# A change to a kernel

A Trainium2 kernel in raw Bass. Each change is traced through the code before it is run; then its result is given, and at the end why.

## The inputs

From the reference program:

~~~python
kernel_name = 'mk_prb_d1_jaxref_r8_455eb1'
~~~

The reference program's inputs, by name, type and shape:

~~~text
L0_attn_hidden_states: float32 [1, 1024, 512]
L0_attn_in_proj_w: float32 [18560, 512]
L0_attn_conv_w: float32 [10240, 1, 4]
L0_attn_conv_b: float32 [10240]
L0_attn_dt_bias: float32 [128]
L0_attn_A_log: float32 [128]
L0_attn_D: float32 [128]
L0_attn_norm_w: float32 [8192]
L0_attn_out_proj_w: float32 [512, 8192]
L0_ffn_c1_w: float32 [16, 512]
L0_ffn_c2_w: float32 [1792, 16]
L0_ffn_w1: float32 [1792, 512]
L0_ffn_w2t: float32 [1792, 512]
~~~

## The kernel

This version passes the check below. Parts that the changes do not touch are left out, as marked.

~~~python
from contextlib import ExitStack
import concourse.bass as bass
from concourse import mybir
F32 = mybir.dt.float32
BF16 = mybir.dt.bfloat16
F32R = mybir.dt.float32r
ALU = mybir.AluOpType
ACT = mybir.ActivationFunctionType
AX = mybir.AxisListType
P = 128
L = 1024
HID = 512
KT = HID // P
NH = 128
HD = 64
DIN = NH * HD
G = 8
N = 128
CW = 4
HG = NH // G
GC = HG * HD
XT = GC // P
WT = XT + 2
HALVES = 2
TH = L // HALVES
CH = TH // P
NT = L // P
# ... lines 28 to 31 left out
RANK = 16
FT = INTER // P
# ... lines 34 to 39 stand in the diff
SLOTS = CH + 2
TURN_TILES = [([], [])] * (SLOTS - 1) + [([], list(range(WT)))]
TURN_LOADS = [[]] * (SLOTS - 1) + [list(range(AHEAD, WT + AHEAD))]
def bc(ap, axis, shape):
    return ap.unsqueeze(axis).broadcast_to(shape)
def build(nc, hidden, wz, wx, wdt, cw, cb, dt_bias, a_log, d_skip, norm_w, wout, c1, c2, w1, w2, out):
    sets = ExitStack()
    with sets:
        def sb(ctx, name, shape, dt=F32):
            return ctx.enter_context(nc.sbuf_tensor(name, shape, dt))
        def pb(ctx, name, shape, dt=F32):
# ... lines 51 to 59 stand in the diff
        halo_dram = nc.dram_tensor("halo_scratch", [G, P, WT * (CW - 1)], F32, kind="Internal").ap()
        acc = sb(sets, "acc", [P, CH, HID])
        xnp = sb(sets, "xnp", [P, 2, KT, TH], F32R)
        ident = sb(sets, "ident", [P, P])
        upper = sb(sets, "upper", [P, 2, P])
        epsc = sb(sets, "epsc", [P, 1])
        wxs = sb(sets, "wxs", [P, 2, KT, P])
# ... lines 67 to 77 stand in the diff
        xnz = sb(ctx, "xnz", [P, KT, TH])
        xn1 = sb(ctx, "xn1", [P, KT, TH])
# ... lines 80 to 96 left out
        v = sb(ctx, "v", [P, NT, NH])
        av = sb(ctx, "av", [P, NT, NH])
        dt = sb(ctx, "dt", [P, NT, NH])
        cs = sb(ctx, "cs", [P, NT, NH])
# ... lines 101 to 107 stand in the diff
        s_late = sem("p_late")
        s_const = sem("p_const")
# ... lines 110 to 121 left out
        s_csT = sem("p_csT")
# ... lines 123 to 130 left out
        s_htc = sem("p_htc")
        s_o = sem("p_o")
# ... lines 133 to 138 stand in the diff
        def normed(t):
            return (xnz if t < CH else xn1)[:, :, (t % CH) * P:(t % CH + 1) * P]
        block = ctx.enter_context(nc.Block())
        @block.sync
        def _(sp):
# ... lines 144 to 146 left out
            sp.dma_start(dtb[:], bc(dt_bias, 0, [P, NH])).then_inc(s_w["dt"], 16)
            sp.dma_start(aneg[:], bc(a_log, 0, [P, NH])).then_inc(s_w["dt"], 16)
# ... lines 149 to 153 left out
            for t in range(2):
                sp.dma_start(wxs[:, t], wx[t]).then_inc(d_wx[t], 16)
# ... lines 156 to 173 stand in the diff
            pool.memset(ident[:], 0.0).then_inc(s_pool, 1)
            pool.memset(upper[:], 1.0).then_inc(s_pool, 1)
            pool.memset(epsc[:], EPS).then_inc(s_const, 1)
            pool.wait_ge(s_pool, 2)
            pool.affine_select(out=ident[:], in_=ident[:], compare_op=ALU.not_equal, fill=1.0, base=0,
                               pattern=[[-1, P]], channel_multiplier=1).then_inc(s_const, 1)
            pool.affine_select(out=upper[:, 0, :], in_=upper[:, 0, :], compare_op=ALU.is_ge, fill=0.0, base=0,
                               pattern=[[1, P]], channel_multiplier=-1).then_inc(s_const, 1)
            pool.iota(ramp[:], pattern=[[-1, BLK]], base=BLK, channel_multiplier=0,
# ... lines 183 to 188 stand in the diff
            act.wait_ge(s_bn, 2 * NT)
            act.activation(rstd[:], mv[:, :, 1], ACT.Sqrt, bias=epsc[:, 0:1]).then_inc(s_std, 1)
            for t in range(NT):
                act.wait_ge(s_xt, t + 1)
                act.activation(normed(t),
                               banks[t % 2][:, 0:HID].rearrange("p (k c) -> p k c", k=KT),
                               ACT.Copy).then_inc(s_xnT, 1)
            act.activation(xnp[:, 0], xnz[:], ACT.Copy).then_inc(s_part, 1)
# ... lines 197 to 202 left out
            for half in range(2):
                act.wait_ge(s_r, half + 1)
                act.activation(tT[:, half * 512:(half + 1) * 512], banks[3][0:RANK, half * 512:(half + 1) * 512],
                               ACT.Copy).then_inc(s_rc, 1)
            for half in range(HALVES):
                act.wait_ge(s_csm, NT + half + 1)
                act.activation(csT[:, half * CH:(half + 1) * CH, :],
                               banks[1][:, half * 512:(half + 1) * 512].rearrange("p (t c) -> p t c", t=CH),
                               ACT.Copy).then_inc(s_csT, 1)
            def tables(half):
# ... lines 213 to 219 stand in the diff
                                   ACT.Exp).then_inc(s_tab, 1)
            tables(0)
            for t in range(NT):
# ... lines 223 to 232 left out
        def _(dve):
# ... lines 234 to 277 left out
            for t in range(NT):
                dve.wait_ge(s_csm, t + 1)
                dve.tensor_copy(cs[:, t, :], banks[t % 2][:, 0:P]).then_inc(s_cs, 1)
                dve.tensor_copy(tot[:, t, :], banks[t % 2][:, P:2 * P]).then_inc(s_cs, 1)
                dve.wait_ge(s_cs, 3 * t + 2)
                dve.tensor_tensor(av[:, t, :], tot[:, t, :], cs[:, t, :], ALU.subtract).then_inc(s_cs, 1)
            dve.wait_ge(s_cs, 3 * NT)
            dve.tensor_scalar(av[:], av[:], 0.0, None, ALU.min).then_inc(s_cs, 1)
            def tables(half):
# ... lines 287 to 297 stand in the diff
            for t in range(NT):
# ... lines 299 to 334 left out
        def _(pe):
# ... lines 336 to 394 left out
            for t in range(NT):
# ... lines 396 to 403 left out
                for n, b in enumerate((1, 0)):
                    pe.wait_ge(s_htc, 2 * t + n + 1)
                    if t + 1 < NT:
                        gate(t + 1, b)
                    pe.wait_ge(s_w["w2b" if b else "w2a"], 16)
                    for f in range(7 * b, 7 * b + 7):
                        last = pe.matmul(banks[2][:, 0:HID], hmT[:, f, :], w2s[:, f, :],
# ... lines 411 to 417 stand in the diff
        stage = sb(ctx, "stage", [P, GC])
# ... lines 419 to 421 left out
        raw = sb(ctx, "raw", [P, 2, CW - 1 + TH])
        conv = sb(ctx, "conv", [P, 2, TH])
        cws = sb(ctx, "cws", [P, 2, WT, CW])
# ... lines 425 to 433 stand in the diff
        xdt = sb(ctx, "xdt", [P, GC])
# ... lines 435 to 439 left out
        gb = sb(ctx, "gb", [P, 2, 2, P])
# ... lines 441 to 443 left out
        d_tab = [sem(f"d_tab{p}") for p in range(2)]
# ... lines 445 to 447 left out
        d_cs = [sem(f"d_cs{b}") for b in range(2)]
# ... lines 449 to 451 left out
        w_hi, w_lo = sem("w_hi"), sem("w_lo")
        d_out, d_acc_in = sem("d_out"), sem("d_acc_in")
        tile_mm, tile_raw, tile_tap, tile_conv, tile_silu = (
            sem(x) for x in ("tile_mm", "tile_raw", "tile_tap", "tile_conv", "tile_silu"))
        conv_step = sem("conv_step")
        g_mm, z_mm, xt_mm, yd_mm, st_mm, yo_mm, yt_mm, o_mm = (
# ... lines 458 to 465 stand in the diff
        passed = sem("passed")
        tileb = banks[0]
        zb, xb, yb = banks[1], banks[2], banks[3]
        def done(count, k):
            return count + (k + 1 + CREDIT)
# ... lines 471 to 474 left out
        def units(eng, body, first_tiles):
            if first_tiles:
                for t in range(WT):
                    first_tiles(t)
            for half in range(HALVES):
                with eng.Fori(0, G // 2 - 1) as i:
                    for p in range(2):
                        body(half, i, p, half)
                for p in range(2):
                    body(half, G // 2 - 1, p, half if p == 0 else half + 1)
        def counts(eng, half, i, p):
            pair = i + half * (G // 2)
            if not isinstance(pair, int):
                pair = eng.snap(pair)
            u = pair * 2 + p
            return pair, u, pair * (2 * CH) + p * CH, pair * (2 * WT) + (p + 1) * WT
        block = ctx.enter_context(nc.Block())
        def group_of_next(half, i, p):
            g = i * 2 + p + 1
            return g % G if isinstance(g, int) else g
# ... lines 495 to 500 stand in the diff
                if isinstance(row, int):
                    row %= G * WT
                sp.wait_ge(w_lo, done(w0, t - 2))
                sp.dma_start(wxs[:, w % 2], wx[row]).then_inc(d_wx[w % 2], 16)
            def load_conv(g, par, nhalf, w0):
                sp.wait_ge(tile_conv, done(w0, -1))
                sp.dma_start(cws[:, par], cw[g]).then_inc(d_cw[par], 16)
                sp.dma_start(cbs[:, par], cb[g]).then_inc(d_cw[par], 16)
                if nhalf == 1:
# ... lines 510 to 523 stand in the diff
                sp.dma_start(stage[:], wz[g, :, k]).then_inc(d_wz, 16)
            def leave(half, q0, c):
# ... lines 526 to 528 left out
                if half == 0:
                    sp.wait_ge(d_out, 16 * (c + 1))
                    sp.dma_start(acc[:, c, :], rest_dram[:, c * HID:(c + 1) * HID]).then_inc(d_acc_in, 16)
            load_conv(0, 0, 0, 0)
            load_conv(1, 1, 0, 0)
            load_tab(0, 0, 0)
            for c in range(2):
                load_cs(0, 0, 0, c)
            for t in range(2, WT + AHEAD):
                load_tile(0, 0, 0, t)
                if WT - 2 <= t < WT - 2 + KT:
                    load_gate(0, 0, t - (WT - 2))
            def body(half, i, p, nhalf):
                pair, u, q0, w0 = counts(sp, half, i, p)
                g = i * 2 + p
                ng = group_of_next(half, i, p)
                more = nhalf < HALVES
                tiles, loads = plan(half, nhalf)
                for s in range(SLOTS):
                    if 1 <= s < CH - 1:
                        load_cs(q0, half, g, s + 1)
                    if s == 0:
                        sp.wait_ge(o_mm, done(q0, -1))
                        sp.dma_start(wos[:], wout[g]).then_inc(d_wo, 16)
                        sp.dma_start(nws[:], norm_w[g]).then_inc(d_wo, 16)
                        if half == 1:
                            sp.wait_ge(st_up, done(q0, -1))
                            sp.dma_start(state[:, 0], state_dram[g]).then_inc(d_state_in, 16)
                    if s == 0 and half == 0:
                        sp.wait_ge(tile_tap, done(w0, -1))
                        sp.dma_start(halo_dram[g], halo[:, p].rearrange("p t c -> p (t c)")).then_inc(d_halo_out, 16)
                    if s == 1:
# ... lines 561 to 565 left out
                        elif after < HALVES * G:
                            load_conv(after % G, p, after // G, w0)
                    if s == 2 and more:
                        sp.wait_ge(o_acc, done(q0, -1))
                        load_tab(ng, 1 - p, nhalf)
                    if s == CH - 1 and more:
                        load_cs(q0 + CH, nhalf, ng, 0)
                    if s == CH and more:
                        load_cs(q0 + CH, nhalf, ng, 1)
                    turn = more and nhalf != half
                    pieces = {CH - 1: (0,), CH: (1, 2), CH + 1: (3,)}
                    if turn:
                        pieces = {CH: (0, 1), CH + 1: (2, 3)}
# ... lines 579 to 593 left out
                    if s == CH + 1 and half == 0:
                        sp.wait_ge(st_up, done(q0, CH - 1))
                        sp.dma_start(state_dram[g], state[:, 0]).then_inc(d_state_out, 16)
# ... lines 597 to 600 left out
            units(sp, body, None)
            sp.wait_ge(d_out, 16 * NT)
            sp.wait_ge(d_state_out, 16 * (G + 1))
# ... lines 604 to 611 stand in the diff
                pe.wait_ge(tile_raw, done(w0, t - 2))
                for k in range(KT):
                    for a, b in ((0, 0), (0, 1), (1, 0)):
                        last = pe.matmul(tileb[:, (w % 2) * 512:(w % 2) * 512 + TH], wxp[:, w % 2, a, k, :],
# ... lines 616 to 622 stand in the diff
                    if nhalf < HALVES:
                        for t in ts:
                            project(w0, 1 - p, t)
                tiles, loads = plan(half, nhalf)
                for s in range(SLOTS):
                    if s < CH:
# ... lines 629 to 636 stand in the diff
                        project_next(tiles[s][0])
                    if s >= 2:
# ... lines 639 to 641 left out
                        pe.wait_ge(x_tok, done(q0, min(s - 1, CH - 1)))
# ... lines 643 to 669 left out
                    if 1 <= s <= CH:
# ... lines 671 to 685 left out
                        if c == 0:
                            if half == 0:
                                pe.wait_ge(st_zero, u + 1)
                            else:
                                pe.wait_ge(d_state_in, (u + (1 - G)) * 16)
                        else:
                            pe.wait_ge(st_up, done(q0, c - 1))
                        if s == 1:
                            pe.wait_ge(z_gate, done(q0, 0))
                        else:
                            pe.wait_ge(o_acc, done(q0, s - 2))
                        for b in range(2):
# ... lines 698 to 703 stand in the diff
                        else:
                            pe.wait_ge(yT_cp, done(q0, -1))
                            pe.wait_ge(tile_silu, done(w0, -1))
                        for k in range(XT):
# ... lines 708 to 713 stand in the diff
                        else:
                            pe.wait_ge(o_acc, done(q0, -1))
                            pe.wait_ge(wz_lo, (u + 1) * KT)
                        for b in range(2):
                            for k in range(KT):
                                for m, x in ((0, 0), (0, 1), (1, 0)):
                                    last = pe.matmul(zb[:, b * 512:(b + 1) * 512], xnp[:, m, k, tok],
# ... lines 721 to 730 stand in the diff
                w = par * WT + t
                act.wait_ge(tile_mm, done(w0, t))
                act.wait_ge(tile_conv, done(w0, t - 2))
                act.wait_ge(tile_tap, done(w0, t - 2))
                act.activation(raw[:, w % 2, CW - 1:], tileb[:, (w % 2) * 512:(w % 2) * 512 + TH],
                               ACT.Copy).then_inc(tile_raw, 1)
# ... lines 737 to 741 left out
            def silu_tile(w0, q0, par, t):
                w = par * WT + t
                act.wait_ge(tile_conv, done(w0, t))
                if q0 is not None:
                    act.wait_ge(yo_mm, done(q0, -1))
                act.activation(xT[par][:, t, :], conv[:, w % 2, :], ACT.Silu).then_inc(tile_silu, 1)
            def split_gate(n, z0, k):
                act.wait_ge(d_wz, (n + (k + 1)) * 16)
# ... lines 750 to 758 stand in the diff
                    split(0, 0, 0, 1)
                copy_raw(0, 0, t)
                split(0, 0, 0, t + 2)
                if t:
                    silu_tile(0, None, 0, t - 1)
                if t >= WT - KT:
# ... lines 765 to 771 stand in the diff
                more = nhalf < HALVES
                turn = nhalf == 1 and half == 0
                tiles, loads = plan(half, nhalf)
                for s in range(SLOTS):
# ... lines 776 to 792 left out
                    if more and s >= CH:
                        if turn and s == CH:
                            act.wait_ge(z_mm, done(q0, CH - 1))
                            for n in range(2):
                                act.wait_ge(d_stage, 16 * (n + 1))
                                act.activation(xnp[:, 0, 2 * n:2 * n + 2].rearrange("p k t -> p (k t)"), stage[:],
                                               ACT.Copy).then_inc(xn_hi, 1)
                        if s == CH:
                            split_gate((u + 1) * KT, q0, 0)
# ... lines 802 to 808 stand in the diff
                        act.wait_ge(o_acc, done(q0, c - 4))
                        act.wait_ge(x_lo, done(q0, min(s - 1, CH - 1)))
                        act.activation(xdt[:], y[:], ACT.Square, accum_out=ssq[:, c:c + 1]).then_inc(y_sq, 1)
                        act.wait_ge(y_sq, done(q0, c))
                        act.activation(rn[:, c:c + 1], ssq[:, c:c + 1], ACT.Ln, scale=1.0 / GC,
                                       bias=epsc[:, 0:1]).then_inc(rn_step, 1)
                        act.wait_ge(rn_step, q0 + (c + 1))
# ... lines 816 to 828 stand in the diff
                        act.wait_ge(y_sum, done(q0, s - 2))
                        act.activation(xtok[:, s % 2], xb[:], ACT.Copy).then_inc(x_tok, 1)
                    if more and s == CH:
                        split_gate((u + 1) * KT, q0, 1)
                    if more:
                        for t in tiles[s][1]:
                            copy_raw(w0, 1 - p, t)
                            if splits(half, i, p, t):
# ... lines 837 to 844 stand in the diff
                    if s < CH:
                        act.wait_ge(z_mm, done(q0, s))
                        act.wait_ge(y_gate, done(q0, s - 1))
                        act.activation(gates[:], zb[:], ACT.Silu).then_inc(z_gate, 1)
# ... lines 849 to 858 stand in the diff
                w = par * WT + t
                if t == 0:
                    pool.wait_ge(d_cw[par], (pair + 1) * 32)
                    if half == 1:
                        pool.wait_ge(d_halo_in[par], (pair + (1 - G // 2)) * 16)
                pool.wait_ge(tile_raw, done(w0, t))
                pool.wait_ge(tile_silu, done(w0, t - 2))
# ... lines 866 to 868 left out
                else:
                    pool.tensor_copy(raw[:, w % 2, 0:CW - 1], halo[:, par, t, :])
                pool.tensor_scalar(conv[:, w % 2], raw[:, w % 2, CW - 1:], cws[:, par, t, CW - 1:CW],
                                   cbs[:, par, t:t + 1], ALU.mult, ALU.add).then_inc(tile_tap, 1)
            def split(w0, par, t):
# ... lines 874 to 892 stand in the diff
                more = nhalf < HALVES
                tiles, loads = plan(half, nhalf)
                for s in range(SLOTS):
                    if more:
                        for t in tiles[s][0]:
# ... lines 898 to 908 stand in the diff
                        pool.wait_ge(y_dg, done(q0, c))
                        pool.tensor_tensor(y[:], y[:], xtok[:, c % 2], ALU.add).then_inc(y_sum, 1)
                    if more:
# ... lines 912 to 931 left out
                    if s == 1:
                        pool.wait_ge(d_wo, (u + 1) * 32)
                        ready(pool)
                        for k in range(XT):
                            last = pool.tensor_scalar(wos[:, k, :], wos[:, k, :], nws[:, k:k + 1], 1.0,
                                                      ALU.mult, ALU.mult)
                        last.then_inc(wo_norm, 1)
            units(pool, body, first)
# ... lines 940 to 946 stand in the diff
                dve.wait_ge(tile_tap, done(w0, t))
                for k in range(CW - 1):
                    if k:
                        dve.wait_ge(conv_step, w0 * 2 + (2 * t + k))
                    last = dve.scalar_tensor_tensor(out=conv[:, w % 2], in0=raw[:, w % 2, k:k + TH],
                                                    scalar=cws[:, par, t, k:k + 1], in1=conv[:, w % 2],
                                                    op0=ALU.mult, op1=ALU.add)
                    last.then_inc(conv_step if k < CW - 2 else tile_conv, 1)
# ... lines 955 to 963 stand in the diff
                if half == HALVES - 1 and c == CH - 1:
# ... lines 965 to 968 left out
                dve.wait_ge(yo_mm, done(q0, c))
                dve.wait_ge(yt_mm, done(q0, c - 1))
                dve.wait_ge(y_sq, done(q0, c - 1))
# ... lines 972 to 974 left out
            def add_out(q0, half, c):
                if half == 1:
                    dve.wait_ge(d_acc_in, 16 * (c + 1))
                dve.wait_ge(o_mm, done(q0, c))
                dve.wait_ge(y_rn, done(q0, c))
                dve.wait_ge(o_acc, done(q0, c - 1))
                dve.scalar_tensor_tensor(out=acc[:, c, :], in0=zb[:, 0:HID], scalar=rn[:, c:c + 1],
                                         in1=acc[:, c, :], op0=ALU.mult, op1=ALU.add).then_inc(o_acc, 1)
            def first(t):
# ... lines 984 to 991 stand in the diff
                turn = nhalf == 1 and half == 0
                tiles, loads = plan(half, nhalf)
# ... lines 994 to 1000 stand in the diff
                                          upper[:].rearrange("p a c -> p (a c)"), ALU.mult).then_inc(g_cp, 1)
# ... lines 1002 to 1009 stand in the diff
                            dve.wait_ge(st_zero, u + 1)
                        if c == 0 and half == 1:
                            dve.wait_ge(d_state_in, (u + (1 - G)) * 16)
                        dve.wait_ge(st_up, done(q0, c - 1))
                        dve.wait_ge(yo_mm, done(q0, c - 1))
# ... lines 1015 to 1025 left out
                    if 1 <= s <= CH:
                        c = s - 1
                        dve.wait_ge(yd_mm, done(q0, c))
                        dve.wait_ge(x_d, done(q0, c))
                        dve.tensor_tensor(xtok[:, c % 2], yb[:], xtok[:, c % 2], ALU.add).then_inc(y_dg, 1)
                    if s == 1:
                        take_state(q0, half, p, 0)
                    if more and s == 1:
                        for t in tiles[s][0]:
# ... lines 1035 to 1045 stand in the diff
                                dve.wait_ge(xn_hi, n + 1)
                                dve.tensor_tensor(xnp[:, 1, 2 * n:2 * n + 2].rearrange("p k t -> p (k t)"), stage[:],
                                                  xnp[:, 0, 2 * n:2 * n + 2].rearrange("p k t -> p (k t)"),
                                                  ALU.subtract).then_inc(xn_lo, 1)
# ... lines 1050 to 1115 left out
~~~

## The check

Each version is built for the chip and then run in the instruction-level simulator with its race detector on. The run must end, and the outputs must be finite and agree with the reference within bounds. A version can fail by a data race, a semaphore race, a deadlock, NaN or inf, wrong values, a read of memory that it has not written, or a refusal by the build. The simulator fills memory that was never written with NaN and refuses most reads of bytes that still belong to an earlier tile.

## Change 1, to the kernel above

~~~diff
--- before.py
+++ after.py
@@ -34,6 +34,9 @@
 FN = INTER // 4
 TABS = 4
 CREDIT = 4
+PARTS = 3
+TAB = 16 * (2 + PARTS)
+SEG = PARTS * HG
 TILES = [([0], [1]), ([2], [3]), ([4], []), ([], [5]), ([], [6, 7]), ([8], [9])]
 LOADS = [[4, 5], [6, 7], [8], [9], [10, 11], [12, 13]]
 AHEAD = 4
@@ -51,9 +54,8 @@
             return ctx.enter_context(nc.psum_tensor(name, shape, dt))
         def sem(name):
             return sets.enter_context(nc.semaphore(name))
-        cs_dram = nc.dram_tensor("cs_scratch", [NT, NH, P], F32, kind="Internal").ap()
+        cs_dram = nc.dram_tensor("cs_scratch", [PARTS, NH, L], BF16, kind="Internal").ap()
         tab_dram = nc.dram_tensor("tab_scratch", [HALVES, G, P, TABS * CH * HG], F32, kind="Internal").ap()
-        cst_dram = nc.dram_tensor("csj_scratch", [HALVES, G, P, CH * HG], F32, kind="Internal").ap()
         state_dram = nc.dram_tensor("state_scratch", [G, P, GC], F32, kind="Internal").ap()
         xn_dram = nc.dram_tensor("xn_scratch", [2, P, 2 * TH], F32, kind="Internal").ap()
         rest_dram = nc.dram_tensor("rest_scratch", [P, CH * HID], F32, kind="Internal").ap()
@@ -67,11 +69,11 @@
         d_wx = [sem(f"d_wx{b}") for b in range(2)]
         banks = [pb(sets, f"bank{i}", [P, 1024]) for i in range(4)]
         prologue(nc, sb, sem, banks, xn_dram, xnp, acc, ident, upper, epsc, hidden, wdt, dt_bias, a_log, c1, c2, w1, w2,
-                 cs_dram, tab_dram, cst_dram, rest_dram, wx, wxs, d_wx)
+                 cs_dram, tab_dram, rest_dram, wx, wxs, d_wx)
         scan(nc, sb, sem, banks, wxs, d_wx, xn_dram, xnp, acc, ident, upper, epsc, wz, wx, cw, cb, d_skip, norm_w, wout,
-             cs_dram, tab_dram, cst_dram, rest_dram, state_dram, halo_dram, out)
+             cs_dram, tab_dram, rest_dram, state_dram, halo_dram, out)
 def prologue(nc, sb, sem, banks, xn_dram, xnp, acc, ident, upper, epsc, hidden, wdt, dt_bias, a_log, c1, c2, w1, w2,
-             cs_dram, tab_dram, cst_dram, rest_dram, wx, wxs, d_wx):
+             cs_dram, tab_dram, rest_dram, wx, wxs, d_wx):
     TT = G * HG
     with ExitStack() as ctx:
         rest = sb(ctx, "rest", [P, CH, HID])
@@ -101,7 +103,7 @@
         tot = sb(ctx, "tot", [P, NT, NH])
         csT = sb(ctx, "csT", [P, NT, P])
         tabs = sb(ctx, "tabs", [P, G, TABS, CH, HG])
-        csj = sb(ctx, "csj", [P, G, CH, HG])
+        csb = sb(ctx, "csb", [P, PARTS, L], BF16)
         s_hid = [sem(f"p_hid{t}") for t in range(NT)]
         s_w = {k: sem(f"p_w_{k}") for k in ("w1", "w2a", "w2b", "c", "dt")}
         s_spill = sem("p_spill")
@@ -133,6 +135,7 @@
         s_add = sem("p_add")
         s_pool = sem("p_pool")
         s_part = sem("p_part")
+        s_seg = sem("p_seg")
         high = banks[2]
         def residual(t):
             return acc[:, t, :] if t < CH else rest[:, t - CH, :]
@@ -156,18 +159,16 @@
             sp.wait_ge(s_xnT, NT)
             sp.dma_start(xn_dram.rearrange("a p f -> p a f"), xn1[:].rearrange("p (a k) t -> p a (k t)", a=2)
                          ).then_inc(s_late, 16)
-            sp.wait_ge(s_csT, 2)
-            sp.dma_start(cs_dram.rearrange("t h p -> h t p"), csT[:]).then_inc(s_spill, 16)
+            sp.wait_ge(s_seg, 2 * PARTS - 1)
+            sp.dma_start(cs_dram.rearrange("m h t -> h m t"), csb[:]).then_inc(s_spill, 16)
             for half in range(HALVES):
                 sp.wait_ge(s_tab, 5 * (half + 1))
                 sp.dma_start(tab_dram[half].rearrange("g p f -> p g f"),
                              tabs[:].rearrange("p g a c h -> p g (a c h)")).then_inc(s_spill, 16)
-                sp.dma_start(cst_dram[half].rearrange("g p f -> p g f"),
-                             csj[:].rearrange("p g c h -> p g (c h)")).then_inc(s_spill, 16)
-                sp.wait_ge(s_spill, 16 * (1 + 2 * (half + 1)))
+                sp.wait_ge(s_spill, 16 * (1 + (half + 1)))
             sp.wait_ge(s_add, NT)
             sp.dma_start(rest_dram, rest[:].rearrange("p c n -> p (c n)")).then_inc(s_spill, 16)
-            sp.wait_ge(s_spill, 16 * (2 + 2 * HALVES))
+            sp.wait_ge(s_spill, 16 * (2 + HALVES))
             sp.wait_ge(s_late, 16)
         @block.gpsimd
         def _(pool):
@@ -183,6 +184,15 @@
                       allow_small_or_imprecise_dtypes=True).then_inc(s_const, 1)
             pool.wait_ge(s_part, 1)
             pool.tensor_tensor(xnp[:, 1], xnz[:], xnp[:, 0], ALU.subtract).then_inc(s_part, 1)
+            pool.wait_ge(s_csT, 2)
+            flat = csT[:].rearrange("p t c -> p (t c)")
+            for m in range(PARTS):
+                if m:
+                    pool.wait_ge(s_seg, 2 * m)
+                pool.tensor_copy(csb[:, m], flat).then_inc(s_seg, 1)
+                if m < PARTS - 1:
+                    pool.wait_ge(s_seg, 2 * m + 1)
+                    pool.tensor_tensor(flat, flat, csb[:, m], ALU.subtract).then_inc(s_seg, 1)
         @block.scalar
         def _(act):
             act.wait_ge(s_const, 4)
@@ -213,7 +223,7 @@
                 c0, c1_ = half * CH, (half + 1) * CH
                 act.wait_ge(s_cs, 3 * NT + 1)
                 if half:
-                    act.wait_ge(s_spill, 16 * (1 + 2 * half))
+                    act.wait_ge(s_spill, 16 * (1 + half))
                 for k, src in ((1, cs), (2, av), (3, tot)):
                     act.activation(tabs[:, :, k].rearrange("p g c h -> p c g h"),
                                    src[:, c0:c1_, :].rearrange("p c (g h) -> p c g h", g=G),
@@ -287,11 +297,10 @@
                 c0, c1_ = half * CH, (half + 1) * CH
                 dt_half = dt[:, c0:c1_, :].rearrange("p c (g h) -> p c g h", g=G)
                 if half:
-                    dve.wait_ge(s_spill, 16 * (1 + 2 * half))
+                    dve.wait_ge(s_spill, 16 * (1 + half))
                 dve.wait_ge(s_tab, 5 * half + 3)
                 for c in range(CH):
                     dve.tensor_copy(tabs[:, :, 0, c, :], dt_half[:, c])
-                    dve.tensor_copy(csj[:, :, c, :], cs[:, c0 + c, :].rearrange("p (g h) -> p g h", g=G))
                     last = dve.tensor_tensor(tabs[:, :, 2, c, :], tabs[:, :, 2, c, :], dt_half[:, c], ALU.mult)
                 last.then_inc(s_tab, 2)
             dve.wait_ge(s_const, 4)
@@ -411,7 +420,7 @@
                                          start=f == 7, stop=f == 6)
                 last.then_inc(s_o, 1)
 def scan(nc, sb, sem, banks, wxs, d_wx, xn_dram, xnp, acc, ident, upper, epsc, wz, wx, cw, cb, d_skip, norm_w, wout,
-         cs_dram, tab_dram, cst_dram, rest_dram, state_dram, halo_dram, out):
+         cs_dram, tab_dram, rest_dram, state_dram, halo_dram, out):
     with ExitStack() as ctx:
         xT = [sb(ctx, f"xT{p}", [P, WT, TH]) for p in range(2)]
         wxp = sb(ctx, "wxp", [P, 2, 2, KT, P], F32R)
@@ -425,9 +434,10 @@
         cbs = sb(ctx, "cbs", [P, 2, WT])
         halo = sb(ctx, "halo", [P, 2, WT, CW - 1])
         tab = sb(ctx, "tab", [P, 2, TABS, CH, HG])
-        csj = sb(ctx, "csj2", [P, 2, CH, HG])
+        segl = sb(ctx, "segl", [SEG + PARTS, 2, TH], BF16)
+        segr = sb(ctx, "segr", [SEG + PARTS, HG, P], BF16)
         dsk = sb(ctx, "dsk", [P, 2, HG])
-        M = [sb(ctx, f"M{b}", [P, HG, P]) for b in range(2)]
+        M = sb(ctx, "M", [P, HG, P])
         state = sb(ctx, "state", [P, 2, GC])
         xtok = sb(ctx, "xtok", [P, 2, GC])
         Mp = sb(ctx, "Mp", [P, 2, HG, P], BF16)
@@ -458,8 +468,9 @@
             sem(x) for x in ("g_mm", "z_mm", "xt_mm", "yd_mm", "st_mm", "yo_mm", "yt_mm", "o_mm"))
         z_gate, x_tok, m_exp, y_sq, y_rn, yT_cp, rn_step = (
             sem(x) for x in ("z_gate", "x_tok", "m_exp", "y_sq", "y_rn", "yT_cp", "rn_step"))
-        m_sub, x_dec, x_d, y_sum = (sem(x) for x in ("m_sub", "x_dec", "x_d", "y_sum"))
-        m_hi, m_min, m_lo, x_hi, x_lo = (sem(x) for x in ("m_hi", "m_min", "m_lo", "x_hi", "x_lo"))
+        x_dec, x_d, y_sum = (sem(x) for x in ("x_dec", "x_d", "y_sum"))
+        m_hi, m_lo, x_hi, x_lo = (sem(x) for x in ("m_hi", "m_lo", "x_hi", "x_lo"))
+        seg_a, seg_b, m_exp_a, seg_one = (sem(x) for x in ("seg_a", "seg_b", "m_exp_a", "seg_one"))
         g_cp, x_dt, m_mul, st_dec, st_up, y_off, y_dg, y_gate, o_acc = (
             sem(x) for x in ("g_cp", "x_dt", "m_mul", "st_dec", "st_up", "y_off", "y_dg", "y_gate", "o_acc"))
         st_zero, wo_norm, halo_zero = sem("st_zero"), sem("wo_norm"), sem("halo_zero")
@@ -495,6 +506,7 @@
         @block.sync
         def _(sp):
             sp.sem_inc(d_state_out, 16)
+            sp.wait_ge(seg_one, 2 + PARTS)
             def load_tile(w0, par, g, t):
                 w = par * WT + t
                 row = g * WT + t
@@ -510,14 +522,14 @@
                     sp.dma_start(halo[:, par].rearrange("p t c -> p (t c)"), halo_dram[g]).then_inc(d_halo_in[par], 16)
             def load_tab(g, par, half):
                 sp.dma_start(tab[:, par].rearrange("p a c h -> p (a c h)"), tab_dram[half, g]).then_inc(d_tab[par], 16)
-                sp.dma_start(csj[:, par].rearrange("p c h -> p (c h)"), cst_dram[half, g]).then_inc(d_tab[par], 16)
+                for m in range(PARTS):
+                    sp.dma_start(segl[m * HG:(m + 1) * HG, par],
+                                 cs_dram[m, bass.ds(g * HG, HG), half * TH:(half + 1) * TH]).then_inc(d_tab[par], 16)
                 sp.dma_start(dsk[:, par], bc(d_skip[g], 0, [P, HG])).then_inc(d_tab[par], 16)
             def load_cs(q0, half, g, c):
-                sp.wait_ge(m_lo, done(q0, c - 2))
-                sp.wait_ge(m_hi, done(q0, c - 2))
-                sp.dma_start(M[c % 2][:],
-                             cs_dram[half * CH + c, bass.ds(g * HG, HG), :].unsqueeze(0).broadcast_to([P, HG, P])
-                             ).then_inc(d_cs[c % 2], 16)
+                sp.wait_ge(seg_b, done(q0, c - 1))
+                t0 = (half * CH + c) * P
+                sp.dma_start(segr[SEG:], cs_dram[:, bass.ds(g * HG, HG), t0:t0 + P]).then_inc(d_cs[c % 2], 16)
             def load_gate(n, g, k):
                 if k or not isinstance(n, int):
                     sp.wait_ge(wz_lo, n + k)
@@ -604,8 +616,28 @@
             sp.wait_ge(d_halo_out, 16 * G)
         @block.tensor
         def _(pe):
-            for s in (tile_mm, g_mm, z_mm, xt_mm, yd_mm, st_mm, yo_mm, yt_mm, o_mm):
+            for s in (tile_mm, g_mm, z_mm, xt_mm, yd_mm, st_mm, yo_mm, yt_mm, o_mm, seg_a, seg_b):
                 pe.sem_inc(s, CREDIT)
+            def segment(q0, par, c, n):
+                for b in range(2):
+                    head = n * (HG // 2) + b * (HG // 4)
+                    last = pe.matmul(yb[:, b * 512:(b + 1) * 512], segl[:, par, c * P:(c + 1) * P],
+                                     segr[:, head:head + HG // 4, :].rearrange("p h t -> p (h t)"),
+                                     start=True, stop=True)
+                last.then_inc(seg_b if n else seg_a, 1)
+            def segment_a(u, pair, q0, par, c):
+                if c == 0:
+                    pe.wait_ge(d_tab[par], (pair + 1) * TAB)
+                pe.wait_ge(d_cs[c % 2], (u * (CH // 2) + (c // 2 + 1)) * 16)
+                segment(q0, par, c, 0)
+            def segment_b(q0, par, c):
+                pe.wait_ge(m_exp_a, done(q0, c))
+                segment(q0, par, c, 1)
+            def first(t):
+                project(0, 0, t)
+                if t == WT - 1:
+                    segment_a(0, 0, 0, 0, 0)
+                    segment_b(0, 0, 0)
             def project(w0, par, t):
                 w = par * WT + t
                 pe.wait_ge(w_lo, done(w0, t))
@@ -616,7 +648,8 @@
                                          xnp[:, b, k, :], start=k == 0 and a + b == 0, stop=k == KT - 1 and a == 1)
                 last.then_inc(tile_mm, 1)
             def body(half, i, p, nhalf):
-                _, u, q0, w0 = counts(pe, half, i, p)
+                pair, u, q0, w0 = counts(pe, half, i, p)
+                npair = pair if p == 0 else pair + 1
                 def project_next(ts):
                     if nhalf == 1 and half == 0 and ts:
                         pe.wait_ge(xn_lo, 2)
@@ -629,8 +662,7 @@
                         tok = slice(s * P, (s + 1) * P)
                         if s == 0:
                             pe.wait_ge(tile_silu, done(w0, 1 - WT))
-                        pe.wait_ge(y_dg, done(q0, max(s - 2, -1)))
-                        pe.wait_ge(g_cp, done(q0, s - 1))
+                        pe.wait_ge(m_exp, done(q0, s))
                         pe.matmul(yb[:, 0:P], xT[p][:, 0, tok], xT[p][:, 1, tok], start=True, stop=True)
                         pe.transpose(yb[:, P:2 * P], xT[p][:, 0, tok], ident[:]).then_inc(g_mm, 1)
                     if s <= CH:
@@ -698,6 +730,16 @@
                             last = pe.matmul(zb[:, b * 512:(b + 1) * 512], xT[p][:, 1, before],
                                              state[:, c % 2, b * 512:(b + 1) * 512], start=True, stop=True)
                         last.then_inc(yo_mm, 1)
+                    ahead = s < CH - 1 or (s == CH and nhalf < HALVES)
+                    if ahead:
+                        if s:
+                            pe.wait_ge(y_dg, done(q0, s - 1))
+                        else:
+                            pe.wait_ge(g_cp, done(q0, 0))
+                        if s < CH - 1:
+                            segment_a(u, pair, q0, p, s + 1)
+                        else:
+                            segment_a(u + 1, npair, q0 + CH, 1 - p, 0)
                     if s < CH:
                         if s:
                             pe.wait_ge(st_up, done(q0, s - 1))
@@ -708,6 +750,11 @@
                             last = pe.transpose(xb[:, k * P:(k + 1) * P], xT[p][:, 2 + k, tok], ident[:])
                         last.then_inc(xt_mm, 1)
                     project_next(tiles[s][1])
+                    if ahead:
+                        if s < CH - 1:
+                            segment_b(q0, p, s + 1)
+                        else:
+                            segment_b(q0 + CH, 1 - p, 0)
                     if s < CH:
                         if s:
                             pe.wait_ge(y_off, done(q0, s - 1))
@@ -721,10 +768,10 @@
                                                      wzp[:, x, k, b * 512:(b + 1) * 512],
                                                      start=k == 0 and m + x == 0, stop=k == KT - 1 and m == 1)
                         last.then_inc(z_mm, 1)
-            units(pe, body, lambda t: project(0, 0, t))
+            units(pe, body, first)
         @block.scalar
         def _(act):
-            for s in (tile_raw, tile_silu, z_gate, x_tok, m_exp, y_sq, y_rn, yT_cp, m_hi, w_hi):
+            for s in (tile_raw, tile_silu, z_gate, x_tok, m_exp_a, m_exp, y_sq, y_rn, yT_cp, m_hi, w_hi):
                 act.sem_inc(s, CREDIT)
             act.wait_ge(halo_zero, 1)
             def copy_raw(w0, par, t):
@@ -750,9 +797,13 @@
                 if k == 0 and z0 is not None:
                     act.wait_ge(z_mm, done(z0, CH - 1))
                 act.activation(wzp[:, 0, k], stage[:], ACT.Copy).then_inc(wz_hi, 1)
-            def decay(q0, c):
-                act.wait_ge(m_min, done(q0, c))
-                act.activation(M[c % 2][:], M[c % 2][:], ACT.Exp).then_inc(m_exp, 1)
+            def decay_a(q0, c):
+                act.wait_ge(seg_a, done(q0, c))
+                act.wait_ge(m_lo, done(q0, c - 1))
+                act.activation(M[:, 0:HG // 2].rearrange("p h t -> p (h t)"), yb[:], ACT.Exp).then_inc(m_exp_a, 1)
+            def decay_b(q0, c):
+                act.wait_ge(seg_b, done(q0, c))
+                act.activation(M[:, HG // 2:].rearrange("p h t -> p (h t)"), yb[:], ACT.Exp).then_inc(m_exp, 1)
             def first(t):
                 if t == 0:
                     split(0, 0, 0, 0)
@@ -765,7 +816,8 @@
                     split_gate(0, None, t - (WT - KT))
                 if t == WT - 1:
                     silu_tile(0, None, 0, t)
-                    decay(0, 0)
+                    decay_a(0, 0)
+                    decay_b(0, 0)
             def body(half, i, p, nhalf):
                 pair, u, q0, w0 = counts(act, half, i, p)
                 npair = pair if p == 0 else pair + 1
@@ -802,7 +854,7 @@
                     if s < CH:
                         act.wait_ge(m_mul, done(q0, s))
                         act.wait_ge(yd_mm, done(q0, s - 1))
-                        act.activation(Mp[:, 0], M[s % 2][:], ACT.Copy).then_inc(m_hi, 1)
+                        act.activation(Mp[:, 0], M[:], ACT.Copy).then_inc(m_hi, 1)
                     if s >= 2:
                         c = s - 2
                         act.wait_ge(y_gate, done(q0, c))
@@ -816,13 +868,13 @@
                         act.activation(rn[:, c:c + 1], rn[:, c:c + 1], ACT.Exp, scale=-0.5).then_inc(y_rn, 1)
                     if more and s > CH:
                         split_gate((u + 1) * KT, q0, 3)
-                    if s == CH - 2:
-                        decay(q0, s + 1)
-                    elif s == CH and more:
-                        decay(q0 + CH, 0)
                     if more:
                         for t in (tiles[s - 1][1] if s else []) + tiles[s][0]:
                             silu_tile(w0, q0, 1 - p, t)
+                    if s < CH - 1:
+                        decay_a(q0, s + 1)
+                    elif s == CH and more:
+                        decay_a(q0 + CH, 0)
                     if s < CH:
                         act.wait_ge(xt_mm, done(q0, s))
                         act.wait_ge(y_dg, done(q0, s - 2))
@@ -837,8 +889,10 @@
                                 split(npair, w0, 1 - p, t + 2)
                             if turn and t:
                                 silu_tile(w0, q0, 1 - p, t - 1)
-                    if s < CH - 2:
-                        decay(q0, s + 1)
+                    if s < CH - 1:
+                        decay_b(q0, s + 1)
+                    elif s == CH and more:
+                        decay_b(q0 + CH, 0)
                     if more and s == SLOTS - 1:
                         for t in tiles[s][1][-1:]:
                             silu_tile(w0, q0, 1 - p, t)
@@ -849,10 +903,18 @@
             units(act, body, first)
         @block.gpsimd
         def _(pool):
-            for s in (w_lo, tile_tap, m_sub, x_dec, x_d, y_sum):
+            for s in (w_lo, tile_tap, x_dec, x_d, y_sum):
                 pool.sem_inc(s, CREDIT)
             pool.memset(raw[:], 0.0).then_inc(halo_zero, 1)
+            pool.memset(segl[:], 1.0).then_inc(seg_one, 1)
+            pool.memset(segr[:], 0.0).then_inc(seg_one, 1)
             pool.wait_ge(halo_zero, 1)
+            pool.wait_ge(seg_one, 2)
+            for m in range(PARTS):
+                if m:
+                    pool.wait_ge(seg_one, 2 + m)
+                pool.affine_select(out=segr[:], in_=segr[:], compare_op=ALU.not_equal, fill=-1.0, base=-m * HG,
+                                   pattern=[[-1, HG], [0, P]], channel_multiplier=1).then_inc(seg_one, 1)
             def ready(eng):
                 eng.sem_inc(passed, 1)
             def tap(pair, w0, par, half, t):
@@ -874,19 +936,12 @@
                 w = par * WT + t
                 pool.wait_ge(w_hi, done(w0, t))
                 pool.tensor_tensor(wxp[:, w % 2, 1], wxs[:, w % 2], wxp[:, w % 2, 0], ALU.subtract).then_inc(w_lo, 1)
-            def subtract(u, q0, par, c):
-                pool.wait_ge(d_cs[c % 2], (u * (CH // 2) + (c // 2 + 1)) * 16)
-                pool.tensor_tensor(M[c % 2][:], M[c % 2][:], bc(csj[:, par, c], 2, [P, HG, P]),
-                                   ALU.subtract).then_inc(m_sub, 1)
             def first(t):
                 if t == 0:
                     split(0, 0, 0)
                     split(0, 0, 1)
                 tap(0, 0, 0, 0, t)
                 split(0, 0, t + 2)
-                if t == WT - 1:
-                    pool.wait_ge(d_tab[0], 48)
-                    subtract(0, 0, 0, 0)
             def body(half, i, p, nhalf):
                 pair, u, q0, w0 = counts(pool, half, i, p)
                 npair = pair if p == 0 else pair + 1
@@ -898,11 +953,6 @@
                             tap(npair, w0, 1 - p, nhalf, t)
                             if splits(half, i, p, t):
                                 split(w0, 1 - p, t + 2)
-                    if s < CH - 1:
-                        subtract(u, q0, p, s + 1)
-                    elif s == CH and more:
-                        pool.wait_ge(d_tab[1 - p], (npair + 1) * 48)
-                        subtract(u + 1, q0 + CH, 1 - p, 0)
                     if 1 <= s <= CH:
                         c = s - 1
                         pool.wait_ge(y_off, done(q0, c))
@@ -940,7 +990,7 @@
         @block.vector
         def _(dve):
             for s in (tile_conv, g_cp, x_dt, m_mul, st_up, y_off, y_dg, y_gate, o_acc,
-                      m_min, m_lo, x_hi, x_lo):
+                      m_lo, x_hi, x_lo):
                 dve.sem_inc(s, CREDIT)
             def convolve(w0, par, t):
                 w = par * WT + t
@@ -955,9 +1005,6 @@
             def split_gate(n, k):
                 dve.wait_ge(wz_hi, n + (k + 1))
                 dve.tensor_tensor(wzp[:, 1, k], stage[:], wzp[:, 0, k], ALU.subtract).then_inc(wz_lo, 1)
-            def bound(q0, c):
-                dve.wait_ge(m_sub, done(q0, c))
-                dve.tensor_scalar(M[c % 2][:], M[c % 2][:], 0.0, None, ALU.min).then_inc(m_min, 1)
             def take_state(q0, half, p, c):
                 dve.wait_ge(st_mm, done(q0, c))
                 dve.wait_ge(st_dec, q0 + (c + 1))
@@ -984,8 +1031,6 @@
                 convolve(0, 0, t)
                 if t >= WT - KT:
                     split_gate(0, t - (WT - KT))
-                if t == WT - 1:
-                    bound(0, 0)
             def body(half, i, p, nhalf):
                 pair, u, q0, w0 = counts(dve, half, i, p)
                 more = nhalf < HALVES
@@ -994,7 +1039,7 @@
                 for s in range(SLOTS):
                     if s < CH:
                         if s == 0:
-                            dve.wait_ge(d_tab[p], (pair + 1) * 48)
+                            dve.wait_ge(d_tab[p], (pair + 1) * TAB)
                         dve.wait_ge(g_mm, done(q0, s))
                         dve.wait_ge(st_mm, done(q0, s - 2))
                         dve.tensor_tensor(gb[:, s % 2].rearrange("p a c -> p (a c)"), yb[:, 0:2 * P],
@@ -1002,8 +1047,9 @@
                     if s < CH:
                         dve.wait_ge(m_exp, done(q0, s))
                         dve.wait_ge(g_cp, done(q0, s))
-                        dve.tensor_tensor(M[s % 2][:], M[s % 2][:], bc(gb[:, s % 2, 0, :], 1, [P, HG, P]),
-                                          ALU.mult).then_inc(m_mul, 1)
+                        dve.scalar_tensor_tensor(out=M[:], in0=M[:], scalar=1.0,
+                                                 in1=bc(gb[:, s % 2, 0, :], 1, [P, HG, P]),
+                                                 op0=ALU.min, op1=ALU.mult).then_inc(m_mul, 1)
                     if 1 <= s <= CH:
                         c = s - 1
                         if c == 0 and half == 0:
@@ -1035,11 +1081,7 @@
                             convolve(w0, 1 - p, t)
                     if s < CH:
                         dve.wait_ge(m_hi, done(q0, s))
-                        dve.tensor_tensor(Mp[:, 1], M[s % 2][:], Mp[:, 0], ALU.subtract).then_inc(m_lo, 1)
-                    if s < CH - 1:
-                        bound(q0, s + 1)
-                    elif s == CH and more:
-                        bound(q0 + CH, 0)
+                        dve.tensor_tensor(Mp[:, 1], M[:], Mp[:, 0], ALU.subtract).then_inc(m_lo, 1)
                     if more and s >= CH:
                         if turn and s == CH:
                             for n in range(2):
~~~

### Trace

**Step 1. Hunks in order.**
- Constants: PARTS=3, TAB=16·5=80, SEG=48. With HG=16, CH=4, WT=10, KT=4, SLOTS=6, CREDIT=4.
- DRAM: cs_scratch becomes [3, 128, 1024] BF16; csj_scratch goes, as do its arguments in the two signatures and calls.
- Prologue buffers: csj becomes csb [P, 3, 1024] BF16; new semaphore s_seg.
- Prologue sync: waits for s_seg 5 and spills csb; s_spill counts shrink.
- Prologue gpsimd: splits csT into three BF16 parts.
- Prologue scalar and vector: s_spill waits rescaled; csj copy removed.
- Scan buffers: segl [51, 2, 512], segr [51, 16, 128]; M becomes a single buffer.
- Semaphores: m_sub and m_min go; seg_a, seg_b, m_exp_a, seg_one arrive.
- Scan sync: waits for seg_one 5; load_tab issues five DMAs; load_cs waits for seg_b and writes `segr[SEG:]`.
- Tensor: segment_a and segment_b into yb (banks[3]), a new `first`, calls in body, and the g_mm gate moves to m_exp.
- Scalar: decay_a and decay_b read yb into M.
- Gpsimd: memsets and affine_selects of segl and segr; subtract removed.
- Vector: bound removed; min and mult fused; d_tab count becomes TAB.

**Step 2. Does the prologue split count correctly?** s_seg goes: copy m=0 →1, subtract →2, copy m=1 (waits 2) →3, subtract (waits 3) →4, copy m=2 (waits 4) →5. `sp.wait_ge(s_seg, 2 * PARTS - 1)` is 5, so the spill follows the last copy. s_spill: cs spill 16, tables 32 and 48, rest 64; `16 * (2 + HALVES)` is 64. The table waits are 32 and 48, and for half 1 scalar and vector wait for 32. Each total is a full count of everything issued so far, so this part closes.

**Step 3. Do segl and segr compute the right difference?** segl is 1.0 everywhere, then rows 0..47 get parts m·16+h of cs at time j; rows 48..50 stay 1. In segr the select fills −1 where p − 16m − h = 0, and rows 48..50 receive the three parts at time i. The contraction over 51 rows gives cs_i − cs_j for each head. Each matmul covers 4 heads × 128 = 512 columns, one fp32 bank; b=0,1 fill yb's 1024 columns. The shapes agree, and the operands are BF16 in SBUF with a PSUM output.

Are the bytes written before the DMAs? Pool raises seg_one to 2 by memsets, then 3, 4, 5 by selects with waits between; `sp.wait_ge(seg_one, 2 + PARTS)` is 5. Closed.

**Step 4. load_cs at start-up.** segr is now one buffer, where M had two, and the wait is `sp.wait_ge(seg_b, done(q0, c - 1))`. `done(count, k)` is count + k + 5.
- c=0: done(0, −1) = 4. PE's `pe.sem_inc(s, CREDIT)` includes seg_b, so it passes.
- c=1: done(0, 0) = 5. This needs one real increment of seg_b.

Which code issues c=1 first? The sync queue's start, untouched by the diff, is `for c in range(2): load_cs(0, 0, 0, c)`, followed by `for t in range(2, WT + AHEAD): load_tile(0, 0, 0, t)` with load_gate inside. So sync stops at seg_b ≥ 5 before any load_tile and any load_gate of the scan.

Formerly c=1 waited for done(0, −1)=4 on m_lo and m_hi, which the credits met. That slack is gone.

**Step 5. Can seg_b reach 5 without those loads?** seg_b is incremented by `last.then_inc(seg_b if n else seg_a, 1)` with n=1, from segment_b. The first call is in PE's `first`, under `if t == WT - 1`, after project(0, 0, 9). So projects 0..9 must all be issued first.

project(0, 0, t) waits for w_lo ≥ done(0, t) and tile_raw ≥ done(0, t−2). For t=9 the second is 0 + 7 + 5 = 12, that is copy_raw of tiles 0..7 with the credit 4.

Scalar does copy_raw in its own `first(t)`, in order. At `t >= WT - KT`, that is t=6, it calls `split_gate(0, None, 0)`, whose first line is `act.wait_ge(d_wz, (n + (k + 1)) * 16)` = 16. The printed increment of d_wz is load_gate's `sp.dma_start(stage[:], wz[g, :, k]).then_inc(d_wz, 16)`. Its first call is in sync's loop at t = WT−2 = 8, behind the blocked load_cs.

Trip by trip: scalar can do at best copy_raw 0..6, so tile_raw reaches 4 + 7 = 11. It stops in split_gate(0, None, 0). PE's project 9 needs 12. PE never reaches segment_b, seg_b stays 4, and sync stays at 5. The cycle is sync → PE → scalar → sync.

**Step 6. Is there an earlier stop or an escape?** Prologue loads only `wx[0]` and `wx[1]` (`for t in range(2)`). Tile 2's weights come from load_tile(0, 0, 0, 2), also behind the block. Scalar's split for tile 2 lies in left-out lines, so whether it stops there on d_wx is not shown; the d_wz chain needs no such line.

Could a credit free d_wz? The printed credit lists (sync's d_state_out, PE's, scalar's, pool's and vector's loops) do not name d_wz, and its DMA count is matched against 16 per gate piece. Could sync skip past its own wait? No: its wait precedes the later DMAs in one instruction stream, and the Trainium skill states that any semaphore wait of a DMA happens on the issuing sequencer before dispatch.

**Step 7. Remaining places, briefly.** d_tab receives one tab, three segl and one dsk DMA: 5·16 = 80 = TAB, matching PE and vector.

M: decay_a(c) waits for m_lo of chunk c−1, the last reader of M. decay_b follows it on scalar's queue, so the overwrite is ordered.

yb: segment_b waits for m_exp_a before overwriting columns decay_a reads; g_mm's matmuls wait for m_exp(s), after decay_b.

exp is now taken before the bound: for i<j the argument is positive and could overflow, then `op0=ALU.min` with 1.0 restores a finite number. The decay range in the inputs is not printed, so whether inf appears stays open. It arises only in decay_a, after seg_a, which PE also reaches only past project 9. It therefore comes after the stop.

**Step 8. Weighing.** The sync wait for seg_b = 5 is met on every schedule, at the start of the scan, with its only producer downstream of loads queued behind it. The possible overflow is later and input-dependent. The forecast is a hang before the first decay block: the single-buffered segr turned the prefetch of chunk 1 into a wait on work that the same queue has yet to feed.

Verdict before the run: it deadlocks (chance of passing: 3 in 100).

### Result

The version deadlocked.

~~~text
DeadlockException: Deadlock detected!
simulate(): machine quiescent with 18 timeline(s) still parked — deadlock:
  core 0 I-11001: parked on SemWait { wait: SyncWait { sync_type: semaphore, id: 169, ant_name: Some("tile_tap"), wait_mode: sem_ge_imm, wait_value: Some(6), wait_reg: None }, receive_overhead_ns: 7 }
  core 0 I-1133: parked on SemWait { wait: SyncWait { sync_type: semaphore, id: 196, ant_name: Some("seg_b"), wait_mode: sem_ge_imm, wait_value: Some(5), wait_reg: None }, receive_overhead_ns: 0 }
  core 0 I-2342: parked on SemWait { wait: SyncWait { sync_type: semaphore, id: 164, ant_name: Some("w_lo"), wait_mode: sem_ge_imm, wait_value: Some(7), wait_reg: None }, receive_overhead_ns: 12 }
[cut]
~~~

## Trying a fix

Steps 4 and 5 found this fault: the `seg_b` wait for 5 is sync's. In the printed part of the message, `w_lo` at 7 is project 2, unfed sooner, as step 6 suspected. Chunk 1's load belongs in slot 0, behind the start-up loads; the slot `CH` prefetch has the same slip.

~~~diff
--- before.py
+++ after.py
@@ -545,6 +545,5 @@
             load_conv(1, 1, 0, 0)
             load_tab(0, 0, 0)
-            for c in range(2):
-                load_cs(0, 0, 0, c)
+            load_cs(0, 0, 0, 0)
             for t in range(2, WT + AHEAD):
                 load_tile(0, 0, 0, t)
@@ -558,5 +557,5 @@
                 tiles, loads = plan(half, nhalf)
                 for s in range(SLOTS):
-                    if 1 <= s < CH - 1:
+                    if s < CH - 1:
                         load_cs(q0, half, g, s + 1)
                     if s == 0:
@@ -583,6 +582,4 @@
                     if s == CH - 1 and more:
                         load_cs(q0 + CH, nhalf, ng, 0)
-                    if s == CH and more:
-                        load_cs(q0 + CH, nhalf, ng, 1)
                     turn = more and nhalf != half
                     pieces = {CH - 1: (0,), CH: (1, 2), CH + 1: (3,)}
~~~

Sync now issues all start-up tile and gate loads before it waits for `seg_b` 5. In later bodies that wait precedes one on `o_mm`, which comes later on PE anyway. Each `d_cs` semaphore still gets two loads per body, so its counts hold. The risk is a second cycle: `decay_a` waits for `m_lo` ahead of `x_tok`, and left-out vector lines could tie the two. A pass is likelier than not. Chance of passing: 77 in 100.

The patched version produced NaN or inf.

~~~text
NonfiniteError: dt.float32@bank3_set:[[1024, 128], [1, 1024]]_acted has 1622 nonfinite elements, 1.23748779296875%
~~~

### A second try, on top of the first

The run shows that the first fault is gone and that the overflow left open in step 7 now shows. The message counts 1622 nonfinite elements in an activated [128, 1024] view of `bank3_set`. `yb` is `banks[3]`, and in the printed lines only `decay_a` and `decay_b` activate all 1024 columns of it. They take `ACT.Exp` of cs_i − cs_j unbounded, while before the change `bound` applied `ALU.min` with 0.0 first. For i below j the difference is positive and, where large, overflows; `op0=ALU.min` in the vector multiply comes too late. A repair has to bound the exponent before Exp. On scalar, Relu with scale −1.0 followed by Exp with scale −1.0 gives exp(min(x, 0)) and needs no other engine. Both halves have the slip, and each pair needs a semaphore between its two activations.

~~~diff
--- before.py
+++ after.py
@@ -472,4 +472,5 @@
         m_hi, m_lo, x_hi, x_lo = (sem(x) for x in ("m_hi", "m_lo", "x_hi", "x_lo"))
         seg_a, seg_b, m_exp_a, seg_one = (sem(x) for x in ("seg_a", "seg_b", "m_exp_a", "seg_one"))
+        m_neg_a, m_neg_b = sem("m_neg_a"), sem("m_neg_b")
         g_cp, x_dt, m_mul, st_dec, st_up, y_off, y_dg, y_gate, o_acc = (
             sem(x) for x in ("g_cp", "x_dt", "m_mul", "st_dec", "st_up", "y_off", "y_dg", "y_gate", "o_acc"))
@@ -769,5 +770,5 @@
         @block.scalar
         def _(act):
-            for s in (tile_raw, tile_silu, z_gate, x_tok, m_exp_a, m_exp, y_sq, y_rn, yT_cp, m_hi, w_hi):
+            for s in (tile_raw, tile_silu, z_gate, x_tok, m_neg_a, m_neg_b, m_exp_a, m_exp, y_sq, y_rn, yT_cp, m_hi, w_hi):
                 act.sem_inc(s, CREDIT)
             act.wait_ge(halo_zero, 1)
@@ -798,8 +799,14 @@
                 act.wait_ge(seg_a, done(q0, c))
                 act.wait_ge(m_lo, done(q0, c - 1))
-                act.activation(M[:, 0:HG // 2].rearrange("p h t -> p (h t)"), yb[:], ACT.Exp).then_inc(m_exp_a, 1)
+                low = M[:, 0:HG // 2].rearrange("p h t -> p (h t)")
+                act.activation(low, yb[:], ACT.Relu, scale=-1.0).then_inc(m_neg_a, 1)
+                act.wait_ge(m_neg_a, done(q0, c))
+                act.activation(low, low, ACT.Exp, scale=-1.0).then_inc(m_exp_a, 1)
             def decay_b(q0, c):
                 act.wait_ge(seg_b, done(q0, c))
-                act.activation(M[:, HG // 2:].rearrange("p h t -> p (h t)"), yb[:], ACT.Exp).then_inc(m_exp, 1)
+                high = M[:, HG // 2:].rearrange("p h t -> p (h t)")
+                act.activation(high, yb[:], ACT.Relu, scale=-1.0).then_inc(m_neg_b, 1)
+                act.wait_ge(m_neg_b, done(q0, c))
+                act.activation(high, high, ACT.Exp, scale=-1.0).then_inc(m_exp, 1)
             def first(t):
                 if t == 0:
~~~

Relu leaves no negative value, so Exp with scale −1.0 stays at or below 1 and cannot overflow. `m_exp_a` and `m_exp` still rise after `yb` is read, so PE's waits hold. The new semaphores start from the scalar credit and rise once per chunk, as `done` expects. The risks are the semaphore total and a fault in later chunks that the early stop hid, such as a cycle through `m_lo`. A pass is likelier than not. Chance of passing: 77 in 100.

The patched version passed the check.

The run confirms the patch as a whole; it was not run on a chip. Both faults are cured: the loads are reordered, and the exponent is bounded before Exp. No run tested the removed slot `CH` prefetch alone, and turn loads there are left out, so that it has the same slip is inferred. The patch issues that load in slot 0 of the next body and adds an activation to each half of the heads. `ALU.min` with 1.0 is now redundant. In "comes too late", the intermediate is meant: the minimum still makes the product finite.

## Why change 1 failed

Two M buffers and the start credit protected the start-up prefetch. With one `segr`, chunk 1 must wait for chunk 0's reader, and that reader must not depend on loads behind the wait. The rule comes from the code and the Trainium skill's DMA page: the issuing sequencer performs a DMA's wait before dispatch. A chip would hang as well (not run).

For the second fault, `bound` protected Exp. Mathematically min(exp(x), 1) equals exp(min(x, 0)), but only the second form never makes an infinity. A later minimum cannot take back an intermediate that the check has already refused.

The trace in hindsight. Steps 4 and 5 decided the deadlock.

Step 5 is false in "It stops in split_gate(0, None, 0)": the printed waits put the stop at tile 2, so scalar's gate split at t=6 is not reached, and neither is the 11 that the step gives for `tile_raw`. PE likewise likely parks in project 2, not at project 9's 12. Step 5's "sync → PE → scalar → sync" also leaves out Pool, whose `split` raises the `w_lo` that PE waits for. Step 6 pointed at this tile-2 stop but left it open because lines are left out.

Step 7 is false in "It arises only in decay_a": `decay_b` applies `ACT.Exp` to the other eight heads. Its doubt about infinity was sound: the second run met nonfinite elements once the deadlock was gone, and the patched version, which bounds the exponent first, passes.

To carry over. When a double buffer becomes single, recheck each prefetch on an in-order queue, at start-up and later: a second prefetch now waits for the first one's consumer, which must not depend on loads queued behind that wait. When a bound is fused into a later instruction, check that what it guarded cannot overflow without it.
